# A change to a kernel

A Trainium2 kernel in raw Bass. Each change is traced through the code before it is run; then its result is given, and at the end why.

## The inputs

From the reference program:

~~~python
kernel_name = 'mk_adaln_d2_jaxref_r8_7abfa1'
~~~

The reference program's inputs, by name, type and shape:

~~~text
L0_attn_x: float32 [1, 1024, 256]
L0_attn_Wq: float32 [256, 256]
L0_attn_bq: float32 [256]
L0_attn_Wk: float32 [256, 256]
L0_attn_bk: float32 [256]
L0_attn_Wv: float32 [256, 256]
L0_attn_bv: float32 [256]
L0_attn_Wg: float32 [256, 256]
L0_attn_bg: float32 [256]
L0_attn_Wo: float32 [256, 256]
L0_attn_bo: float32 [256]
L0_ffn_gate_W_packed: int32 [2048, 128]
L0_ffn_gate_scales: float32 [2048, 8]
L0_ffn_up_W_packed: int32 [2048, 128]
L0_ffn_up_scales: float32 [2048, 8]
L0_ffn_down_W_packed: int32 [256, 1024]
L0_ffn_down_scales: float32 [256, 64]
L0_c: float32 [1, 256]
L0_wmod: float32 [256, 1536]
L1_attn_Wq: float32 [256, 256]
L1_attn_bq: float32 [256]
L1_attn_Wk: float32 [256, 256]
L1_attn_bk: float32 [256]
L1_attn_Wv: float32 [256, 256]
L1_attn_bv: float32 [256]
L1_attn_Wo: float32 [256, 256]
L1_attn_bo: float32 [256]
L1_ffn_ln1_w: float32 [256]
L1_ffn_ln2_w: float32 [256]
L1_ffn_Wq: float32 [256, 256]
L1_ffn_Wk: float32 [256, 256]
L1_ffn_Wv: float32 [256, 256]
L1_ffn_Wo: float32 [256, 256]
L1_ffn_A: float32 [256, 16]
L1_ffn_B: float32 [16, 1024]
L1_ffn_W_in_base: float32 [1024, 256]
L1_ffn_W_up_base: float32 [1024, 256]
L1_ffn_W_down: float32 [256, 1024]
L1_c: float32 [1, 256]
L1_wmod: float32 [256, 1536]
~~~

## The kernel

This version passes the check below. Parts that the changes do not touch are left out, as marked.

~~~python
from contextlib import ExitStack
import numpy as np
import concourse.bass as bass
from concourse import mybir
ALU = mybir.AluOpType
ACT = mybir.ActivationFunctionType
AX = mybir.AxisListType.X
F32 = mybir.dt.float32
F32R = mybir.dt.float32r
BF16 = mybir.dt.bfloat16
I32 = mybir.dt.int32
U16 = mybir.dt.uint16
P = 128
T = 1024
D = 256
H = 16
DH = D // H
NT = T // P
KC = D // P
HALF = 512
NH = T // HALF
# ... lines 22 to 26 left out
VW = P + 8
# ... lines 28 to 33 left out
ROWMAX_LAG = 6
def p1_width(qt, ch):
    return min(HALF, (qt + 1) * P - ch * HALF)
def p2_cols(c, kt):
    q0 = max(kt * P, c * HALF)
# ... lines 39 to 45 stand in the diff
    holder = [None] * RING
    total = H * len(P1)
    def in_ring(what, i):
        nonlocal used
        b = used % RING
# ... lines 51 to 66 left out
    for i in range(steps + 1):
# ... lines 68 to 77 left out
        if i >= 1:
            g, s = divmod(i - 1, len(P2))
            c, kt = P2[s]
            if kt == 4 * c + 3:
                order.append(("copy", 2 * g + c))
# ... lines 83 to 87 left out
def build(nc, a, out):
    ctx = ExitStack()
    with ctx:
# ... lines 91 to 94 left out
        def overlay(*groups):
            made, most, size = [], 0, {F32: 4, F32R: 4, I32: 4, BF16: 2, U16: 2}
            for group in groups:
                with ExitStack() as e:
                    made.append([e.enter_context(nc.sbuf_tensor(*x)) for x in group])
                most = max(most, sum(int(np.prod(x[1][1:])) * size[x[2]] for x in group))
            sb("hold_" + groups[0][0][0], [P, most // 4], F32)
            return made
        x = sb("x", [P, NT, D])
        xn = sb("xn", [P, NT, D])
        y = xn[:, :, :].rearrange("p a b -> p (a b)").rearrange("p (c t) -> p c t", c=KC)
        rest = xn[:, 0:4, :].rearrange("p a b -> p (a b)").rearrange("p (c t) -> p c t", c=2)
        att = xn
# ... lines 108 to 116 stand in the diff
            [("wmod1", [P, KC, 1536], F32)],
            [("parts", [P, 2, 3, T], BF16), ("vp", [P, NT, H, 32], F32)],
            [("b_hi", [P, F1], F32R), ("m_hi", [P, T], F32R)])
        raw = sb("raw", [P, 4, KC, D])
        pk = "packed"
        (packed, wf_hi, wf_lo, wd, nib, sgn, dbl, r16, gl, it, it_hi, it_lo), _l0, (nat,), (qr, kr) = overlay(
            [(pk, [P, 3 * F0], I32), ("wf_hi", [P, 2, 6 * P], F32R), ("wf_lo", [P, 2, 6 * P], F32R),
             ("wd", [P, 2, 6 * P], F32), ("nib", [P, 2, 3 * P], U16), ("sgn", [P, 2, 3 * P], U16),
             ("dbl", [P, 2, 3 * P], BF16), ("r16", [P, 3 * P], U16), ("gl", [P, 2, HALF], F32),
             ("it", [P, 2, HALF], F32), ("it_hi", [P, 2, HALF], F32R), ("it_lo", [P, 2, HALF], F32R)],
            [("packed_", [P, 3 * F0], I32), ("v1", [P, NT, 2, VW], F32), ("g", [P, NT, D], F32),
             ("qT", [P, KC, T], F32), ("cum", [P, 4, 2, VW], F32), ("km", [P, 2, 2, VW], F32)],
# ... lines 129 to 134 stand in the diff
        osb = t1
        (bqk0, bv0, bg0), (rb,) = overlay(
            [("bqk0", [P, 2 * D], F32), ("bv0", [P, D], F32), ("bg0", [P, D], F32)],
            [("rb", [P, T], F32)])
        bqk1 = sb("bqk1", [P, 2 * D])
        rope_c = sb("rope_c", [P, 2, NT, DH])
# ... lines 141 to 159 left out
        bd = sb("bd", [P, VW])
# ... lines 161 to 173 left out
        woa = sb("woa", [P, KC, 96])
        b_raw = sb("b_raw", [P, F1])
        psum = ctx.enter_context(nc.psum_tensor("psum", [P, 8, HALF], F32))
        bank = [psum[:, i, :] for i in range(8)]
        scr = nc.dram_tensor("parts_scratch", [4, P, 3, T], BF16, kind="Internal").ap()
        names = """ld_x ld_vec ld_wmod0 ld_wmod0b ld_raw0 ld_bias ld_rope ld_packed ld_scales ld_wmod1
            ld_raw1 ld_raw2 ld_a ld_b
            idz ident_ok const_ok vp_ones kr_ones a_rep_ok b_zero
            silu_c mod_mm mod_cp mod_1 mod_2 mod_ok vec_t vec_ok s4 nib_ok
            wt_t wt_hi wt_lo
            ln_stats ln_mv ln_ve ln_sd ln_rs ln_xn ln_t ln_f ln_hi ln_hl
            pj vj qk_b v_b g_b rp_t1 rp_t2 rp_add el_ex el_f sg
            q_t q_e kv kmd cu oc cd cr ca att_w
            att_t at_e wo_m ysem bt x_upd
            qt sp_h sp_r sp_m sp_l pw qr_ld0 qr_ld1 vp_e
            p1_s p1_mx m_max m_step m_t m_c m_ld0 m_ld1 s2 ex pv ob ot at_r
            u_t ss_ok ss_ve ss_sd ss_rs dg rb_m rb_ok a_f a_hi_s woa_m woa_ok ab
# ... lines 191 to 193 left out
        S = {n: sem(n) for n in names}
        block = ctx.enter_context(nc.Block())
        @block.sync
        def _(sp):
            def load(dst, src, s):
                sp.dma_start(dst, src).then_inc(S[s], 16)
# ... lines 200 to 230 left out
            for i, n in enumerate("qkvo"):
                load(raw[:, i], a[f"L1_attn_W{n}"].rearrange("(o p) k -> p o k", p=P), "ld_raw1")
            load(a_nat[:, :, :], a["L1_ffn_A"].rearrange("(o p) r -> p o r", p=P), "ld_a")
            sp.wait_ge(S["b_zero"], 1)
            for i in range(3):
                load(b_raw[32 * i:32 * i + R, :], a["L1_ffn_B"], "ld_b")
            sp.wait_ge(S["mod_mm"], 2)
            load(wmod1[:, :, :], a["L1_wmod"].rearrange("(c p) n -> p c n", p=P), "ld_wmod1")
            sp.wait_ge(S["wt_t"], 9)
            for i, n in enumerate("qkvo"):
                load(raw[:, i], a[f"L1_ffn_W{n}"].rearrange("(o p) k -> p o k", p=P), "ld_raw2")
            def spread(l, w2):
# ... lines 243 to 249 stand in the diff
                    sp.dma_start(dst[DH * slot:DH * (slot + 1), 8 * dt:8 * dt + 8, :],
                                 scr[w2, :, part, :].rearrange("(h d) t -> d h t", d=DH)
                                 ).then_inc(S[f"qr_ld{dt}"], 16)
            def row_max(l, h):
                n = H * l + h
                sp.wait_ge(S["m_c"], n + 1)
                sp.dma_start(qr[PARTS_ROWS:PARTS_ROWS + 3, h, :], m3T[0:3 * NT, h % 2, :]
                             ).then_inc(S[f"m_ld{h % 2}"], 16)
            for l in range(2):
                for w2 in range(4):
                    spread(l, w2)
                for h in range(H):
                    row_max(l, h)
            sp.wait_ge(S["s2"], 2 * 2 * GROUPS * len(P2))
            sp.wait_ge(S["p1_s"], 2 * H * len(P1))
# ... lines 265 to 271 left out
            for v in range(4):
                sp.wait_ge(S["x_upd"], 12 + v + 1)
                sp.dma_start(xout[:, 2 * v:2 * v + 2, :], x[:, 2 * v:2 * v + 2, :]).then_inc(S["out_done"], 16)
            sp.wait_ge(S["out_done"], 64)
        @block.tensor
        def _(pe):
            def mm3(dst, st_hi, st_lo, mv_hi, mv_lo, first, last):
                pe.matmul(dst, st_hi, mv_hi, start=first, stop=False)
                pe.matmul(dst, st_hi, mv_lo, start=False, stop=False)
                return pe.matmul(dst, st_lo, mv_hi, start=False, stop=last)
            def weight(i, src, split_before=0):
                b = bank[WT_BANK[i]]
                if split_before:
                    pe.wait_ge(S["wt_lo"], split_before)
                for kc in range(KC):
                    for o in range(KC):
                        m = pe.transpose(b[:, kc * D + o * P:kc * D + (o + 1) * P],
                                         src[:, o, kc * P:(kc + 1) * P], ident[:, :])
                m.then_inc(S["wt_t"], 1)
            def layer_norm(n):
                for u in range(4):
                    half, dt = divmod(u, 2)
                    pe.wait_ge(S["ln_xn"], 8 * n + 4 * half + 4)
                    if n == 1 and u == 3:
                        pe.wait_ge(S["mod_cp"], 4)
                    for j in range(4):
                        m = pe.transpose(bank[u][:, j * P:(j + 1) * P],
                                         xn[:, 4 * half + j, dt * P:(dt + 1) * P], ident[:, :])
                    m.then_inc(S["ln_t"], 1)
            def token_major(t, dst, c0, c1):
                for kc in range(KC):
                    m = mm3(dst, h_hi[:, kc, t * P:(t + 1) * P], h_lo[:, kc, t * P:(t + 1) * P],
                            w_hi[:, kc, c0:c1], w_lo[:, kc, c0:c1], kc == 0, kc == KC - 1)
# ... lines 305 to 312 left out
                    m.then_inc(S["att_t"], 1)
            def out_projection(k):
                for u in range(4):
                    half, dt = divmod(u, 2)
# ... lines 317 to 323 stand in the diff
                for v in range(4):
                    pe.wait_ge(S["ysem"], 4 * r + 2 * (v // 2) + 2)
                    if v >= 2:
                        pe.wait_ge(S["x_upd"], 4 * r + v - 1)
# ... lines 328 to 350 left out
            def mlp_in(f, n):
# ... lines 352 to 358 left out
                tok = slice(half * HALF, (half + 1) * HALF)
                for kc in range(KC):
                    w = slice(kc * P, (kc + 1) * P)
                    m = mm3(bank[4][:, :], wf_hi[:, b, w], wf_lo[:, b, w], h_hi[:, kc, tok], h_lo[:, kc, tok],
                            kc == 0, kc == KC - 1 and f == 0)
                if f == 1:
                    m = pe.matmul(bank[4][:, :], b_hi[0:96, i * P:(i + 1) * P], m_hi[0:96, tok],
# ... lines 366 to 369 left out
                for kc in range(KC):
                    w = slice(2 * P + kc * P, 2 * P + (kc + 1) * P)
                    m = mm3(bank[5][:, :], wf_hi[:, b, w], wf_lo[:, b, w], h_hi[:, kc, tok], h_lo[:, kc, tok],
                            kc == 0, kc == KC - 1)
# ... lines 374 to 396 left out
            def modulation(wmod, l, b, j):
                for kc in range(KC):
                    m = pe.matmul(bank[b][:, j:j + 1], wmod[:, kc, j * P:(j + 1) * P], silc[:, l, kc:kc + 1],
                                  start=kc == 0, stop=kc == KC - 1)
# ... lines 401 to 407 left out
            for i in range(4):
                weight(i, raw0[:, i], max(i - 1, 0))
            layer_norm(0)
            weight(4, raw0[:, 4], 3)
            pe.wait_ge(S["mod_cp"], 1)
            pe.wait_ge(S["wt_lo"], 4)
            pe.wait_ge(S["ld_wmod0b"], 16)
            pe.wait_ge(S["ln_f"], 4)
            for t in range(NT):
                pe.wait_ge(S["ln_hl"], 2 * (t // 4) + 2)
                if t == 1:
                    pe.wait_ge(S["wt_hi"], 5)
# ... lines 420 to 426 left out
            def q_transpose(t):
                pe.wait_ge(S["el_f"], t + 1)
                if t >= 2:
                    pe.wait_ge(S["q_e"], t - 1)
                elif t == 0:
                    pe.wait_ge(S["ln_f"], 4)
                for dt in range(KC):
                    m = pe.transpose(bank[t % 2][:, dt * P:(dt + 1) * P], qk[:, t, dt * P:(dt + 1) * P], ident[:, :])
                m.then_inc(S["q_t"], 1)
            def kv_chunk(c):
# ... lines 437 to 448 stand in the diff
                t, r = divmod(c, 2)
                rows = slice(CHUNK * r, CHUNK * (r + 1))
                pe.wait_ge(S["cu"], c + 1)
                pe.wait_ge(S["q_e"], t + 1)
                if r == 0 and t >= 2:
                    pe.wait_ge(S["ca"], t - 1)
                for f in range(2):
                    m = pe.matmul(bank[4 + t % 2][rows, f * VW:(f + 1) * VW],
                                  qT[:, f, c * CHUNK:(c + 1) * CHUNK], cum[:, c % 4, f, :], start=True, stop=True)
                m.then_inc(S["oc"], 1)
            pe.wait_ge(S["const_ok"], 1)
            pe.wait_ge(S["v_b"], 8)
            pe.wait_ge(S["g_b"], 8)
# ... lines 462 to 467 stand in the diff
                        pe.wait_ge(S["ld_wmod1"], 16)
# ... lines 469 to 500 stand in the diff
            pe.wait_ge(S["wt_lo"], 7)
            pe.wait_ge(S["wt_hi"], 9)
            for t in range(NT):
                pe.wait_ge(S["ln_hl"], 8 + 2 * (t // 4) + 2)
# ... lines 505 to 510 left out
            for w in range(8):
# ... lines 512 to 515 left out
                for j in range(4):
                    c0 = is_k * D + dt * P
                    m = pe.transpose(bank[w % 4][:, j * P:(j + 1) * P], qk[:, 4 * half + j, c0:c0 + P], ident[:, :])
                m.then_inc(S["qt"], 1)
            def attention(l):
# ... lines 521 to 524 left out
                def bank_free(before):
                    if before is None:
# ... lines 527 to 530 left out
                    elif what == "rowmax":
# ... lines 532 to 534 left out
                for what, i, *at in ORDER:
                    if what == "max":
# ... lines 537 to 544 left out
                        m = pe.matmul(b[:, 0:w], qr[0:PARTS_ROWS, h, qt * P:(qt + 1) * P],
                                      kr[0:PARTS_ROWS, h, ch * HALF:ch * HALF + w], start=True, stop=not diag)
# ... lines 547 to 549 left out
                    elif what == "rowmax":
# ... lines 551 to 556 left out
                    elif what == "score":
# ... lines 558 to 573 left out
                    elif what == "value":
# ... lines 575 to 581 left out
                        for j in range(2 * at[0], 2 * at[0] + 2):
                            m = pe.matmul(bank[3][32 * j:32 * j + 32, q0 - c * HALF:q0 - c * HALF + w],
                                          vp[:, kt, 4 * gp + j, :], pt[:, n % 4, j % 2, 0:w],
                                          start=kt == 0, stop=kt == 4 * c + 3)
                        m.then_inc(S["pv"], 1)
                    elif what == "out":
                        n = 8 * l + i
                        pe.wait_ge(S["ob"], n + 1)
                        bank_free(at[1])
                        for j in range(4):
                            m = pe.transpose(bank[at[0]][:, j * P:(j + 1) * P], osb[:, n % 2, j * P:(j + 1) * P], ident[:, :])
                        m.then_inc(S["ot"], 1)
# ... lines 594 to 611 stand in the diff
            for v in range(4):
                pe.wait_ge(S["ln_f"], 12 + 2 * (v // 2) + 2)
                for j in range(2):
                    for dt in range(KC):
                        m = pe.transpose(bank[4 + v][:, j * D + dt * P:j * D + (dt + 1) * P],
                                         hT[:, dt, (2 * v + j) * P:(2 * v + j + 1) * P], ident[:, :])
# ... lines 618 to 622 left out
            for w in range(8):
# ... lines 624 to 627 left out
                tok = slice(half * HALF, (half + 1) * HALF)
                for kc in range(KC):
                    c0 = is_k * D + dt * P
                    m = mm3(bank[w % 4][:, :], w_hi[:, kc, c0:c0 + P], w_lo[:, kc, c0:c0 + P],
                            h_hi[:, kc, tok], h_lo[:, kc, tok], kc == 0, kc == KC - 1)
# ... lines 633 to 636 left out
                    pe.wait_ge(S["vp_e"], 8 + t - 1)
                token_major(t, bank[5 + 2 * (t % 2)][:, 0:D], 512, 768).then_inc(S["vj"], 1)
            attention(1)
            attention_transposes(2)
            for half in range(2):
# ... lines 642 to 648 stand in the diff
                pe.wait_ge(S["h_ok"], 2 * half + 2)
                tok = slice(half * HALF, (half + 1) * HALF)
                for kc in range(KC):
                    m = mm3(bank[4 + half][0:96, :], a_hi[:, kc, :], a_lo[:, kc, :], h_hi[:, kc, tok], h_lo[:, kc, tok],
                            kc == 0, kc == KC - 1)
# ... lines 654 to 656 left out
            pe.wait_ge(S["at_e"], 12)
# ... lines 658 to 661 left out
        def _(act):
            def weight_hi(i, dst, off):
                act.wait_ge(S["wt_t"], i + 1)
                act.copy(dst[:, :, off:off + D], bank[WT_BANK[i]][:, :].rearrange("p (c k) -> p c k", c=KC)
                         ).then_inc(S["wt_hi"], 1)
# ... lines 667 to 669 left out
            def layer_norm_mod(n):
                l, second = divmod(n, 2)
                act.wait_ge(S["mod_ok"], (1, 2, 3, 3)[n])
                for u in range(4):
                    half, dt = divmod(u, 2)
                    act.wait_ge(S["ln_t"], 4 * n + u + 1)
                    act.activation(hT[:, dt, half * HALF:(half + 1) * HALF], bank[u][:, :], ACT.Identity,
                                   scale=onep[:, l, 6 * second + 2 + dt:6 * second + 3 + dt],
                                   bias=mod[:, l, 6 * second + dt:6 * second + dt + 1]).then_inc(S["ln_f"], 1)
            def attention_out(k):
# ... lines 680 to 686 stand in the diff
                        q = act.copy(dst, b[:, :])
                    q.then_inc(S["at_e"], 1)
            def projected(k):
                act.wait_ge(S["mod_ok"], k + 2)
                for u in range(4):
                    half, dt = divmod(u, 2)
                    act.wait_ge(S["wo_m"], 4 * k + u + 1)
                    act.activation(y[:, dt, half * HALF:(half + 1) * HALF], bank[2 + u][:, :], ACT.Identity,
                                   scale=gate[:, k, 4 + dt:5 + dt], bias=gbo[:, k, dt:dt + 1]).then_inc(S["ysem"], 1)
            def v_copy(l):
                for t in range(NT):
                    act.wait_ge(S["vj"], 8 * (l + 1) + t + 1)
                    if l == 0 and t == 0:
                        act.wait_ge(S["vp_ones"], 1)
                    act.copy(vp[:, t, :, 0:DH], bank[5 + 2 * (t % 2)][:, 0:D].rearrange("p (h d) -> p h d", h=H)
                             ).then_inc(S["vp_e"], 1)
            def split(l):
# ... lines 704 to 718 stand in the diff
            def attention(l):
                for what, i, *at in ORDER:
                    if what == "score":
                        gp, s = divmod(i, len(P2))
# ... lines 723 to 728 left out
                        act.activation(pt[:, n % 4, :, 0:w], psum[:, b:b + 2, 0:w], ACT.Exp, scale=0.25
                                       ).then_inc(S["ex"], 1)
                    elif what == "rowmax":
# ... lines 732 to 735 left out
                        act.copy(m3T[0:3 * NT, i % 2, :], bank[at[0]][:, :].bitcast(BF16)[0:3 * NT, 0:P]
                                 ).then_inc(S["m_c"], 1)
                    elif what == "copy":
# ... lines 739 to 743 left out
                        act.copy(osb[:, n % 2, :], bank[3][:, :]).then_inc(S["ob"], 1)
            def mlp_weights_hi(f, i):
# ... lines 746 to 748 left out
                for k, (b, c0, c1) in enumerate([(6, 0, 512), (7, 512, 768)]):
                    act.wait_ge(S["wf_t"], 2 * n + k + 1)
                    act.copy(wf_hi[:, i % 2, c0:c1], bank[b][:, 0:c1 - c0]).then_inc(S["wf_h"], 1)
            def mlp(f, func):
                units = 2 * FC[f]
                for n in range(units + 1):
                    N = 2 * FC_BASE[f] + n
                    if n < units:
# ... lines 757 to 763 left out
                        act.copy(it_hi[:, N % 2, :], it[:, N % 2, :]).then_inc(S["it_h"], 1)
# ... lines 765 to 767 left out
            act.copy(vec[:, :, :], bank[4][:, 0:7 * KC].rearrange("p (i c) -> p i c", c=KC)).then_inc(S["vec_ok"], 1)
# ... lines 769 to 771 left out
            for i in range(4):
                weight_hi(i, w_hi, i * D)
            layer_norm_mod(0)
            weight_hi(4, woT[0], 0)
            for t in range(NT):
                act.wait_ge(S["rp_add"], t + 1)
                act.activation(t1[:, t % 2, :], qk[:, t, :], ACT.Exp, bias=minus1[:, :]).then_inc(S["el_ex"], 1)
            act.wait_ge(S["g_b"], 8)
            act.activation(g[:, :, :], g[:, :, :], ACT.Sigmoid).then_inc(S["sg"], 1)
            for t in range(NT):
                act.wait_ge(S["q_t"], t + 1)
# ... lines 783 to 796 stand in the diff
                half, dt = divmod(u, 2)
                act.activation(y[:, dt, half * HALF:(half + 1) * HALF], bank[u][:, :], ACT.Identity,
                               scale=gate[:, 0, 10 + dt:11 + dt]).then_inc(S["ysem"], 1)
            layer_norm_std(2)
            layer_norm_mod(2)
            v_copy(0)
# ... lines 803 to 813 stand in the diff
                act.wait_ge(S["u_t"], t // 2 + 1)
                if t >= 2:
                    act.wait_ge(S["ss_ok"], t - 1)
                act.activation(t2[:, t % 2, 0:D], bank[4 + t // 2][:, (t % 2) * D:(t % 2 + 1) * D], ACT.Square,
# ... lines 818 to 820 left out
            for half in range(2):
                act.wait_ge(S["rb_m"], half + 1)
                act.copy(rb[:, half * HALF:(half + 1) * HALF], bank[4 + half][:, :]).then_inc(S["rb_ok"], 1)
            for u in range(4):
                half, dt = divmod(u, 2)
                act.wait_ge(S["a_f"], u + 1)
                act.copy(h_hi[:, dt, half * HALF:(half + 1) * HALF], t2[:, u % 2, :]).then_inc(S["a_hi_s"], 1)
# ... lines 828 to 831 left out
            for u in range(4):
                half, dt = divmod(u, 2)
                act.wait_ge(S["h_f"], u + 1)
                act.copy(h_hi[:, dt, half * HALF:(half + 1) * HALF], t2[:, u % 2, :]).then_inc(S["h_hi_s"], 1)
# ... lines 836 to 840 left out
            for u in range(4):
                half, dt = divmod(u, 2)
                act.wait_ge(S["fs"], u + 1)
                act.activation(y[:, dt, half * HALF:(half + 1) * HALF], hT[:, dt, half * HALF:(half + 1) * HALF],
                               ACT.Identity, scale=gate[:, 1, 10 + dt:11 + dt]).then_inc(S["ysem"], 1)
        @block.vector
        def _(ve_):
            dve = ve_
            def weight_lo(i, n, off):
# ... lines 850 to 862 stand in the diff
                dve.wait_ge(S["ln_mv"], 8 * n + 8)
                dve.tensor_scalar(ve[:, :], mv[:, :, 1], 1e-5, None, ALU.add).then_inc(S["ln_ve"], 1)
                dve.wait_ge(S["ln_sd"], n + 1)
                dve.reciprocal(rs[:, :], sd[:, :]).then_inc(S["ln_rs"], 1)
                dve.wait_ge(S["ln_rs"], n + 1)
                for t in range(NT):
                    dve.tensor_scalar(xn[:, t, :], x[:, t, :], mv[:, t, 0:1], rs[:, t:t + 1],
                                      ALU.subtract, ALU.mult).then_inc(S["ln_xn"], 1)
            def halves(n):
                for u in range(5):
                    if u < 4:
                        half, dt = divmod(u, 2)
                        dve.wait_ge(S["ln_f"], 4 * n + u + 1)
                        tok = slice(half * HALF, (half + 1) * HALF)
                        dve.tensor_copy(h_hi[:, dt, tok], hT[:, dt, tok]).then_inc(S["ln_hi"], 1)
                    if u >= 1:
                        half, dt = divmod(u - 1, 2)
                        dve.wait_ge(S["ln_hi"], 4 * n + u)
                        tok = slice(half * HALF, (half + 1) * HALF)
                        dve.tensor_tensor(h_lo[:, dt, tok], hT[:, dt, tok], h_hi[:, dt, tok].bitcast(F32),
                                          ALU.subtract).then_inc(S["ln_hl"], 1)
# ... lines 884 to 911 left out
            def rope_cos(l, t):
# ... lines 913 to 915 left out
                dve.tensor_tensor(t1[:, t % 2, :].rearrange("p (h d) -> p h d", d=DH),
                                  qk[:, t, :].rearrange("p (h d) -> p h d", d=DH),
                                  rope_c[:, l, t, :].unsqueeze(1).to_broadcast([P, 2 * H, DH]), ALU.mult
                                  ).then_inc(S["rp_t1"], 1)
            def rope_add(l, t):
                dve.wait_ge(S["rp_t1"], 8 * l + t + 1)
                dve.wait_ge(S["rp_t2"], 8 * l + t + 1)
                dve.scalar_tensor_tensor(qk[:, t, :], t1[:, t % 2, :], 1.0 - l, t2[:, t % 2, :], ALU.add, ALU.add
                                         ).then_inc(S["rp_add"], 1)
            def update(r):
                dve.wait_ge(S["ln_xn"], 8 * (r + 1))
                for v in range(4):
# ... lines 928 to 933 stand in the diff
                        n, half = divmod(w, 2)
                        dve.wait_ge(S["sp_h"], 8 * l + w + 1)
# ... lines 936 to 949 stand in the diff
                        n = H * len(P1) * l + i
                        h, (qt, ch) = i // len(P1), P1[i % len(P1)]
                        dve.wait_ge(S["p1_s"], n + 1)
                        if i % len(P1) == 0 and H * l + h >= 2:
# ... lines 954 to 961 left out
                    elif what == "out":
# ... lines 963 to 973 left out
            def dequantise_bits(i):
                g2 = packed[:, 0:2 * F0].bitcast(U16).rearrange("p (m f k two) -> p m f k two", m=2, f=FC[0], two=2)
                d2 = packed[:, 2 * F0:3 * F0].bitcast(U16).rearrange("p (o f k two) -> p o f k two", o=2, f=FC[0], two=2)
                if i >= 1:
                    dve.wait_ge(S["w_sc"], i)
                dve.tensor_scalar(r16[:, 0:2 * P].rearrange("p (m k) -> p m k", m=2), g2[:, :, i, :, 0], 255, None,
                                  ALU.bitwise_and)
                dve.tensor_scalar(r16[:, 2 * P:3 * P].rearrange("p (o k) -> p o k", o=2), d2[:, :, i, :, 0], 255,
                                  None, ALU.bitwise_and).then_inc(S["dq"], 1)
                dve.wait_ge(S["dq"], 5 * i + 1)
                for k, s in enumerate((6, 2)):
                    dve.tensor_scalar(nib[:, k, :], r16[:, :], s, 0x1C0, ALU.logical_shift_left, ALU.bitwise_and)
                for k, s in enumerate((12, 8)):
                    q = dve.tensor_scalar(sgn[:, k, :], r16[:, :], s, 0x8000, ALU.logical_shift_left,
                                          ALU.bitwise_and)
                q.then_inc(S["dq"], 1)
            def dequantise_value(i):
                dve.wait_ge(S["dq"], 5 * i + 2)
                dve.tensor_scalar(nib[:, :, :], nib[:, :, :], 0x3E00, None, ALU.bitwise_or).then_inc(S["dq"], 1)
                dve.wait_ge(S["dq"], 5 * i + 3)
                dve.tensor_scalar(dbl[:, :, :], nib[:, :, :].bitcast(BF16), 2.0, -0.25, ALU.mult, ALU.add
                                  ).then_inc(S["dq"], 1)
                dve.wait_ge(S["dq"], 5 * i + 4)
                dve.tensor_tensor(dbl[:, :, :], dbl[:, :, :], nib[:, :, :].bitcast(BF16), ALU.min
                                  ).then_inc(S["dq"], 1)
                dve.wait_ge(S["dq"], 5 * i + 5)
                dve.tensor_tensor(nib[:, :, :], dbl[:, :, :].bitcast(U16), sgn[:, :, :], ALU.bitwise_or
                                  ).then_inc(S["nib_ok"], 1)
            def mlp_weights_lo(f, i):
# ... lines 1003 to 1005 left out
                for k, (b, c0, c1) in enumerate([(6, 0, 512), (7, 512, 768)]):
                    dve.wait_ge(S["wf_h"], 2 * n + k + 1)
                    dve.tensor_tensor(wf_lo[:, i % 2, c0:c1], bank[b][:, 0:c1 - c0],
                                      wf_hi[:, i % 2, c0:c1].bitcast(F32), ALU.subtract).then_inc(S["wf_l"], 1)
            def mlp(f):
                units = 2 * FC[f]
                for n in range(units):
# ... lines 1013 to 1017 left out
                    dve.tensor_tensor(it[:, N % 2, :], bank[5][:, :], gl[:, N % 2, :], ALU.mult).then_inc(S["it_s"], 1)
                    if n % 2 == 0 and n // 2 + 1 < FC[f]:
                        mlp_weights_lo(f, n // 2 + 1)
                    if f == 0 and n // 2 + 2 < FC[f]:
# ... lines 1022 to 1027 stand in the diff
                weight_lo(i, i, i * D)
            halves(0)
            dve.wait_ge(S["ld_bias"], 96)
            dve.wait_ge(S["ld_rope"], 32)
            dve.memset(v1[:, :, :, P:VW], 1.0)
            def elu_add(t):
                dve.wait_ge(S["el_ex"], t + 1)
                dve.scalar_tensor_tensor(qk[:, t, :], t1[:, t % 2, :], 1.0, qk[:, t, :], ALU.min, ALU.max
                                         ).then_inc(S["el_f"], 1)
            for s in range(NT + 2):
                if s < NT:
                    dve.wait_ge(S["pj"], s + 1)
                    dve.tensor_tensor(qk[:, s, :], bank[4 + 2 * (s % 2)][:, :], bqk0[:, :], ALU.add
# ... lines 1041 to 1043 left out
                if s < NT:
                    dve.wait_ge(S["vj"], s + 1)
                    vg = bank[5 + 2 * (s % 2)]
                    dve.tensor_tensor(v1[:, s, :, 0:P], vg[:, 0:D].rearrange("p (f k) -> p f k", f=2),
                                      bv0[:, :].rearrange("p (f k) -> p f k", f=2), ALU.add).then_inc(S["v_b"], 1)
                    dve.tensor_tensor(g[:, s, :], vg[:, D:2 * D], bg0[:, :], ALU.add).then_inc(S["g_b"], 1)
# ... lines 1050 to 1062 stand in the diff
                                  ).then_inc(S["ca"], 1)
            modulation_copy(1, 0, 3, 4, 12)
# ... lines 1065 to 1074 stand in the diff
                    if c >= 4:
# ... lines 1076 to 1083 stand in the diff
            dve.wait_ge(S["ld_scales"], 64)
# ... lines 1085 to 1101 stand in the diff
            layer_norm(2)
            halves(2)
            for s in range(NT + 1):
                if s < NT:
                    dve.wait_ge(S["pj"], 8 + s + 1)
                    dve.tensor_tensor(qk[:, s, :], bank[4 + 2 * (s % 2)][:, :], bqk1[:, :], ALU.add
                                      ).then_inc(S["qk_b"], 1)
                    rope_cos(1, s)
                if s >= 1:
# ... lines 1111 to 1120 stand in the diff
            dve.reciprocal(rs[:, :], sd[:, :]).then_inc(S["ss_rs"], 1)
            dve.wait_ge(S["ss_rs"], 1)
            for t in range(NT):
                dve.tensor_scalar(t1[:, t // 4, (t % 4) * P:(t % 4 + 1) * P], ident[:, :], rs[:, t:t + 1], None, ALU.mult
                                  ).then_inc(S["dg"], 1)
            def scaled(w, f_sem, hi_sem, ok_sem, ok_base):
                for u in range(5):
                    if u < 4:
                        half, dt = divmod(u, 2)
                        tok = slice(half * HALF, (half + 1) * HALF)
# ... lines 1131 to 1133 left out
                        dve.scalar_tensor_tensor(t2[:, u % 2, :], hT[:, dt, tok], vec[:, w, dt:dt + 1], rb[:, tok],
                                                 ALU.mult, ALU.mult).then_inc(S[f_sem], 1)
                    if u >= 1:
                        half, dt = divmod(u - 1, 2)
                        tok = slice(half * HALF, (half + 1) * HALF)
                        dve.wait_ge(S[hi_sem], u)
                        dve.tensor_tensor(h_lo[:, dt, tok], t2[:, (u - 1) % 2, :], h_hi[:, dt, tok].bitcast(F32),
                                          ALU.subtract).then_inc(S[ok_sem], 1)
# ... lines 1142 to 1148 left out
            dve.tensor_tensor(a_lo[:, :, :], a_rep[:, :, :], a_hi[:, :, :].bitcast(F32), ALU.subtract
# ... lines 1150 to 1153 left out
            dve.tensor_tensor(b_hi[32:64, :], b_raw[32:64, :], b_hi[32:64, :].bitcast(F32), ALU.subtract
                              ).then_inc(S["bst"], 1)
            for half in range(2):
                tok = slice(half * HALF, (half + 1) * HALF)
# ... lines 1158 to 1162 left out
                dve.tensor_copy(m_hi[0:96, tok], t2[0:96, half, :]).then_inc(S["mm_h"], 1)
                dve.wait_ge(S["mm_h"], half + 1)
                dve.tensor_tensor(m_hi[64:96, tok], t2[64:96, half, :], m_hi[64:96, tok].bitcast(F32), ALU.subtract
# ... lines 1166 to 1169 left out
            for u in range(4):
                half, dt = divmod(u, 2)
                tok = slice(half * HALF, (half + 1) * HALF)
                dve.tensor_tensor(hT[:, dt, tok], bank[u][:, :], hT[:, dt, tok], ALU.add).then_inc(S["fs"], 1)
            update(3)
        @block.gpsimd
        def _(pool):
# ... lines 1177 to 1188 left out
            pool.affine_select(out=bd[:, P:VW], in_=bd[:, P:VW], compare_op=ALU.is_ge, fill=0.0, base=0,
# ... lines 1190 to 1195 left out
            pool.affine_select(out=bd[:, P:VW], in_=bd[:, P:VW], compare_op=ALU.is_ge, fill=0.0, base=DH - 1,
# ... lines 1197 to 1199 left out
            def rope_sin(l, t):
# ... lines 1201 to 1203 left out
                for i in range(2):
                    if l == 0:
                        v = [z.rearrange("p (h j two) -> p h two j", h=2 * H, two=2) for z in (t2[:, t % 2, :], qk[:, t, :])]
                        s = rope_s[:, l, t, :].rearrange("p (j two) -> p two j", two=2)[:, i, :]
                    else:
                        v = [z.rearrange("p (h two j) -> p h two j", h=2 * H, two=2) for z in (t2[:, t % 2, :], qk[:, t, :])]
# ... lines 1210 to 1222 left out
            for t in range(NT):
                pool.wait_ge(S["ca"], t + 1)
                pool.tensor_tensor(att[:, t, :], att[:, t, :], g[:, t, :], ALU.mult).then_inc(S["att_w"], 1)
            def mlp(f):
# ... lines 1227 to 1242 left out
                for n in range(2 * FC[f]):
# ... lines 1244 to 1247 left out
                    pool.tensor_tensor(it_lo[:, N % 2, :], it[:, N % 2, :], it_hi[:, N % 2, :].bitcast(F32),
                                       ALU.subtract).then_inc(S["it_l"], 1)
# ... lines 1250 to 1259 left out
            def attention(l):
                for what, i, *at in ORDER:
                    if what == "max" and i % len(P1) == len(P1) - 1:
# ... lines 1263 to 1270 left out
                        pool.tensor_tensor(mr[:, :], m8[:, b, :], m3[:, b, 0, :], ALU.subtract).then_inc(S["m_step"], 1)
# ... lines 1272 to 1274 left out
                        pool.tensor_tensor(m3[:, b, 2, :], mr[:, :], m3[:, b, 1, :], ALU.subtract
# ... lines 1276 to 1279 left out
def rope_tables():
    f = np.float32
    cos, sin = np.zeros((2, T, DH), f), np.zeros((2, T, DH), f)
    inv = (f(1.0) / np.power(f(10000.0), np.arange(0, DH, 2, dtype=f) / f(DH))).astype(f)
    ang = np.arange(T, dtype=f)[:, None] * inv[None, :]
# ... lines 1285 to 1287 left out
    ang = np.arange(1, T + 1, dtype=f)[:, None] * theta[None, :]
# ... lines 1289 to 1297 left out
def kernel(**inputs):
# ... lines 1299 to 1309 left out
    out = nc.dram_tensor("out_0", (1, T, D), _mybir.dt.float32, kind="ExternalOutput").ap()
# ... lines 1311 to 1313 left out
~~~

## The check

Each version is built for the chip and then run in the instruction-level simulator with its race detector on. The run must end, and the outputs must be finite and agree with the reference within bounds. A version can fail by a data race, a semaphore race, a deadlock, NaN or inf, wrong values, a read of memory that it has not written, or a refusal by the build. The simulator fills memory that was never written with NaN and refuses most reads of bytes that still belong to an earlier tile.

## Change 1, to the kernel above

~~~diff
--- before.py
+++ after.py
@@ -39,7 +39,8 @@
     return q0, (c + 1) * HALF - q0
 def is_diag(c, kt):
     return kt // 4 == c
-WT_BANK = (6, 7, 6, 7, 6, 4, 5, 4, 5, 4, 5, 6)
+WT_BANK = (6, 7, 6, 7, 6, 6, 7, 0, 1, 6, 7, 0)
+KV_BANK = (2, 3, 6)
 RING = 3
 def attention_order():
     order, done, used = [], 0, 0
@@ -108,9 +109,11 @@
         hT = sb("hT", [P, KC, T])
         h_hi = sb("h_hi", [P, KC, T], F32R)
         h_lo = sb("h_lo", [P, KC, T], F32R)
-        (w_hi, w_lo), (attT,) = overlay(
+        (w_hi, w_lo), (attT2,), (parts2,) = overlay(
             [("w_hi", [P, KC, 1024], F32R), ("w_lo", [P, KC, 1024], F32R)],
-            [("attT", [P, KC, T], F32)])
+            [("attT", [P, KC, T], F32)],
+            [("parts2", [P, 2, 3, T], BF16)])
+        attT = (hT, hT, attT2)
         woT = [sb(f"woT{i}", [P, KC, D]) for i in range(2)]
         (wmod0, raw0), (wmod1,), (parts, vp), (b_hi, m_hi) = overlay(
             [("wmod0", [P, KC, 1536], F32), ("raw0", [P, 5, KC, D], F32)],
@@ -129,6 +132,7 @@
             [("nat", [P, 3 * F0], F32)],
             [("qr", [P, H, T], BF16), ("kr", [P, H, T], BF16)])
         _, v1, g, qT, cum, km = _l0
+        part_sets = [parts[:, 0], parts[:, 1], parts2[:, 0], parts2[:, 1]]
         (qk,), (pt,) = overlay([("qk", [P, NT, 2 * D], F32)], [("pt", [P, 4, 2, HALF], F32)])
         t1 = sb("t1", [P, 2, HALF])
         t2 = sb("t2", [P, 2, HALF])
@@ -243,7 +247,7 @@
                 dt, is_k = divmod(w2, 2)
                 n = 4 * l + w2
                 sp.wait_ge(S["sp_l"], 2 * (n + 1))
-                sp.dma_start(scr[w2], parts[:, w2 % 2]).then_inc(S["pw"], 16)
+                sp.dma_start(scr[w2], part_sets[w2][:, :, :]).then_inc(S["pw"], 16)
                 sp.wait_ge(S["pw"], 16 * (n + 1))
                 dst, order = (kr, (1, 1, 2, 2, 0, 1)) if is_k else (qr, (0, 1, 0, 1, 0, 2))
                 for slot, part in enumerate(order):
@@ -317,7 +321,7 @@
                     pe.wait_ge(S["at_e"], 4 * k + 2 * half + 2)
                     for kc in range(KC):
                         m = pe.matmul(bank[2 + u][:, :], woT[k][:, kc, dt * P:(dt + 1) * P],
-                                      attT[:, kc, half * HALF:(half + 1) * HALF],
+                                      attT[k][:, kc, half * HALF:(half + 1) * HALF],
                                       start=kc == 0, stop=kc == KC - 1)
                     m.then_inc(S["wo_m"], 1)
             def update(r):
@@ -437,12 +441,12 @@
                 t, r = divmod(c, 2)
                 rows = slice(CHUNK * r, CHUNK * (r + 1))
                 pe.wait_ge(S["el_f"], t + 1)
-                if c == 2:
+                if c == 3:
                     pe.wait_ge(S["cu"], 1)
-                elif c > 2:
-                    pe.wait_ge(S["kmd"], c - 2)
+                elif c > 3:
+                    pe.wait_ge(S["kmd"], c - 3)
                 for f in range(2):
-                    m = pe.matmul(bank[2 + c % 2][:, f * VW:(f + 1) * VW],
+                    m = pe.matmul(bank[KV_BANK[c % 3]][:, f * VW:(f + 1) * VW],
                                   qk[rows, t, D + f * P:D + (f + 1) * P], v1[rows, t, f, :], start=True, stop=True)
                 m.then_inc(S["kv"], 1)
             def out_chunk(c):
@@ -462,6 +466,7 @@
             pe.wait_ge(S["mod_cp"], 2)
             q_transpose(0)
             kv_chunk(0)
+            kv_chunk(1)
             for c in range(16):
                 if c % 2 == 0 and c >= 4:
                     if c == 4:
@@ -469,32 +474,34 @@
                     m = modulation(wmod1, 1, 7, (c - 4) // 2)
                     if c == 14:
                         m.then_inc(S["mod_mm"], 1)
-                if c + 1 < 16:
-                    if (c + 1) % 2 == 0:
-                        q_transpose((c + 1) // 2)
-                    kv_chunk(c + 1)
+                if c + 2 < 16:
+                    if c % 2 == 0:
+                        q_transpose(c // 2 + 1)
+                    kv_chunk(c + 2)
                 out_chunk(c)
             pe.wait_ge(S["q_e"], 8)
             pe.wait_ge(S["mod_cp"], 3)
             attention_transposes(0)
+            pe.wait_ge(S["ld_raw1"], 64)
+            for i in range(2):
+                pe.wait_ge(S["at_e"], i + 1)
+                weight(5 + i, raw[:, i])
             pe.wait_ge(S["ca"], 8)
             out_projection(0)
+            pe.wait_ge(S["wt_lo"], 6)
             update(0)
             pe.wait_ge(S["x_upd"], 4)
             mlp_weights(0, 0)
-            pe.wait_ge(S["ld_raw1"], 64)
-            for i in range(2):
+            for i in range(2, 4):
                 weight(5 + i, raw[:, i])
             for j in range(6, 12):
                 m = modulation(wmod1, 1, 3, j)
             m.then_inc(S["mod_mm"], 1)
+            pe.wait_ge(S["wt_lo"], 7)
+            pe.wait_ge(S["wt_hi"], 9)
             layer_norm(1)
-            for i in range(2, 4):
-                weight(5 + i, raw[:, i], 4 + i - 1)
             pe.wait_ge(S["ln_f"], 8)
             pe.wait_ge(S["ln_hl"], 8)
-            pe.wait_ge(S["wt_lo"], 7)
-            pe.wait_ge(S["wt_hi"], 9)
             mlp(0)
             update(1)
             layer_norm(2)
@@ -594,18 +601,22 @@
                 pe.wait_ge(S["p1_mx"], H * len(P1) * (l + 1))
             attention(0)
             attention_transposes(1)
+            pe.wait_ge(S["ld_raw2"], 64)
+            for i in range(2):
+                pe.wait_ge(S["at_e"], 4 + i + 1)
+                weight(9 + i, raw[:, i])
             out_projection(1)
+            pe.wait_ge(S["wt_lo"], 9)
             update(2)
-            pe.wait_ge(S["x_upd"], 12)
-            pe.wait_ge(S["ld_raw2"], 64)
-            for i in range(3):
-                weight(9 + i, raw[:, i])
+            weight(11, raw[:, 2])
             pe.wait_ge(S["a_rep_ok"], 2)
             for kc in range(KC):
                 for o in range(KC):
-                    m = pe.matmul(bank[7][:, kc * 96:(kc + 1) * 96], raw[:, 3, o, kc * P:(kc + 1) * P],
+                    m = pe.matmul(bank[1][:, kc * 96:(kc + 1) * 96], raw[:, 3, o, kc * P:(kc + 1) * P],
                                   a_rep[:, o, :], start=o == 0, stop=o == KC - 1)
             m.then_inc(S["woa_m"], 1)
+            pe.wait_ge(S["wt_lo"], 10)
+            pe.wait_ge(S["woa_ok"], 1)
             layer_norm(3)
             pe.wait_ge(S["wt_lo"], 10)
             pe.wait_ge(S["woa_ok"], 1)
@@ -642,7 +653,7 @@
                 pe.wait_ge(S["at_e"], 8 + 2 * half + 2)
                 for kc in range(KC):
                     m = pe.matmul(bank[2 + half][0:96, :], woa[:, kc, :],
-                                  attT[:, kc, half * HALF:(half + 1) * HALF], start=kc == 0, stop=kc == KC - 1)
+                                  attT[2][:, kc, half * HALF:(half + 1) * HALF], start=kc == 0, stop=kc == KC - 1)
                 m.then_inc(S["z_m"], 1)
             pe.wait_ge(S["ab"], 2)
             for half in range(2):
@@ -680,7 +691,7 @@
                 for u in range(4):
                     half, dt = divmod(u, 2)
                     act.wait_ge(S["att_t"], 4 * k + u + 1)
-                    b, dst = bank[(6, 7, 0, 1)[u]], attT[:, dt, half * HALF:(half + 1) * HALF]
+                    b, dst = bank[(6, 7, 0, 1)[u]], attT[k][:, dt, half * HALF:(half + 1) * HALF]
                     if k == 1:
                         q = act.activation(dst, b[:, :], ACT.Identity, bias=vec[:, 3, dt:dt + 1])
                     else:
@@ -704,15 +715,15 @@
                 def middle(w):
                     act.wait_ge(S["sp_r"], 8 * l + w + 1)
                     n, half = divmod(w, 2)
-                    act.copy(parts[:, n % 2, (1, 2)[n % 2], half * HALF:(half + 1) * HALF], rest[:, w % 2, :]
+                    act.copy(part_sets[n][:, (1, 2)[n % 2], half * HALF:(half + 1) * HALF], rest[:, w % 2, :]
                              ).then_inc(S["sp_m"], 1)
                 for w in range(9):
                     if w < 8:
                         n, half = divmod(w, 2)
                         act.wait_ge(S["qt"], 8 * l + w + 1)
-                        if 4 * l + n >= 2:
-                            act.wait_ge(S["pw"], 16 * (4 * l + n - 1))
-                        act.copy(parts[:, n % 2, (0, 1)[n % 2], half * HALF:(half + 1) * HALF], bank[w % 4][:, :]
+                        if l == 1:
+                            act.wait_ge(S["pw"], 16 * (n + 1))
+                        act.copy(part_sets[n][:, (0, 1)[n % 2], half * HALF:(half + 1) * HALF], bank[w % 4][:, :]
                                  ).then_inc(S["sp_h"], 1)
                     if w >= 1:
                         middle(w - 1)
@@ -783,14 +794,14 @@
                 act.copy(qT[:, :, t * P:(t + 1) * P], bank[t % 2][:, 0:D].rearrange("p (c k) -> p c k", c=KC)
                          ).then_inc(S["q_e"], 1)
             attention_out(0)
+            for i in range(2):
+                weight_hi(5 + i, w_hi, i * D)
             projected(0)
             mlp_weights_hi(0, 0)
-            for i in range(2):
-                weight_hi(5 + i, w_hi, i * D)
+            weight_hi(7, w_hi, 2 * D)
+            weight_hi(8, woT[1], 0)
             layer_norm_std(1)
             layer_norm_mod(1)
-            weight_hi(7, w_hi, 2 * D)
-            weight_hi(8, woT[1], 0)
             mlp(0, ACT.Gelu_apprx_tanh)
             act.wait_ge(S["fdn"], 2 * FC[0])
             for u in range(4):
@@ -803,11 +814,12 @@
             split(0)
             attention(0)
             attention_out(1)
+            for i in range(2):
+                weight_hi(9 + i, w_hi, i * D)
             projected(1)
-            for i in range(3):
-                weight_hi(9 + i, w_hi, i * D)
+            weight_hi(11, w_hi, 2 * D)
             act.wait_ge(S["woa_m"], 1)
-            act.copy(woa[:, :, :], bank[7][:, 0:192].rearrange("p (c k) -> p c k", c=KC)).then_inc(S["woa_ok"], 1)
+            act.copy(woa[:, :, :], bank[1][:, 0:192].rearrange("p (c k) -> p c k", c=KC)).then_inc(S["woa_ok"], 1)
             layer_norm_std(3)
             layer_norm_mod(3)
             for t in range(NT):
@@ -850,13 +862,14 @@
                 dve.wait_ge(S["wt_hi"], i + 1)
                 dve.tensor_tensor(w_lo[:, :, off:off + D], bank[WT_BANK[i]][:, :].rearrange("p (c k) -> p c k", c=KC),
                                   w_hi[:, :, off:off + D].bitcast(F32), ALU.subtract).then_inc(S["wt_lo"], 1)
-            def layer_norm(n):
-                for t in range(NT):
+            def layer_norm_stats(n, t0):
+                for t in range(t0, t0 + 2):
                     if n == 0:
                         dve.wait_ge(S["ld_x"], 32)
                     else:
                         dve.wait_ge(S["x_upd"], 4 * (n - 1) + t // 2 + 1)
                     dve.bn_stats(stats[:, t, :], x[:, t, :]).then_inc(S["ln_stats"], 1)
+            def layer_norm(n):
                 for t in range(NT):
                     dve.wait_ge(S["ln_stats"], 8 * n + t + 1)
                     dve.bn_aggr(mv[:, t, :], stats[:, t, :]).then_inc(S["ln_mv"], 1)
@@ -928,6 +941,10 @@
                     dve.wait_ge(S["bt"], 4 * r + v + 1)
                     dve.tensor_tensor(x[:, 2 * v:2 * v + 2, :], bank[6 + v % 2][:, :].rearrange("p (t d) -> p t d", t=2),
                                       x[:, 2 * v:2 * v + 2, :], ALU.add).then_inc(S["x_upd"], 1)
+                    if r < 3 and v >= 1:
+                        layer_norm_stats(r + 1, 2 * v - 2)
+                if r < 3:
+                    layer_norm_stats(r + 1, 6)
             def split(l):
                 for w in range(9):
                     if w < 8:
@@ -936,14 +953,14 @@
                         if w >= 2:
                             dve.wait_ge(S["sp_l"], 8 * l + w - 1)
                         dve.tensor_tensor(rest[:, w % 2, :], bank[w % 4][:, :],
-                                          parts[:, n % 2, (0, 1)[n % 2], half * HALF:(half + 1) * HALF], ALU.subtract
+                                          part_sets[n][:, (0, 1)[n % 2], half * HALF:(half + 1) * HALF], ALU.subtract
                                           ).then_inc(S["sp_r"], 1)
                     if w >= 1:
                         n, half = divmod(w - 1, 2)
                         tok = slice(half * HALF, (half + 1) * HALF)
                         dve.wait_ge(S["sp_m"], 8 * l + w)
-                        dve.tensor_tensor(parts[:, n % 2, (2, 0)[n % 2], tok], rest[:, (w - 1) % 2, :],
-                                          parts[:, n % 2, (1, 2)[n % 2], tok], ALU.subtract).then_inc(S["sp_l"], 1)
+                        dve.tensor_tensor(part_sets[n][:, (2, 0)[n % 2], tok], rest[:, (w - 1) % 2, :],
+                                          part_sets[n][:, (1, 2)[n % 2], tok], ALU.subtract).then_inc(S["sp_l"], 1)
             def attention(l):
                 for what, i, *at in ORDER:
                     if what == "max":
@@ -1022,6 +1039,8 @@
                         (dequantise_bits, dequantise_value)[n % 2](n // 2 + 2)
             dve.memset(mx[:, :, :, :], -3.0e38)
             dve.memset(ones[:, :], 1.0)
+            for t0 in range(0, NT, 2):
+                layer_norm_stats(0, t0)
             layer_norm(0)
             modulation_first()
             for i in range(4):
@@ -1050,13 +1069,20 @@
                     rope_cos(0, s)
                 if 1 <= s <= NT:
                     rope_add(0, s - 1)
-            def normalise(t):
+            def denominators(t):
                 dve.wait_ge(S["oc"], 2 * t + 2)
+                if t:
+                    dve.wait_ge(S["cr"], t)
                 b = bank[4 + t % 2][:, 0:2 * VW].rearrange("p (f e) -> p f e", f=2)
                 dve.tensor_scalar(rc[:, 0, :, :], b[:, :, P:VW], 1e-6, None, ALU.add).then_inc(S["cd"], 1)
+            def reciprocals(t):
                 dve.wait_ge(S["cd"], t + 1)
+                if t:
+                    dve.wait_ge(S["ca"], t)
                 dve.reciprocal(rc[:, 1, :, :], rc[:, 0, :, :]).then_inc(S["cr"], 1)
+            def normalise(t):
                 dve.wait_ge(S["cr"], t + 1)
+                b = bank[4 + t % 2][:, 0:2 * VW].rearrange("p (f e) -> p f e", f=2)
                 dve.tensor_tensor(att[:, t, :].rearrange("p (f h d) -> p f h d", f=2, h=8),
                                   b[:, :, 0:P].rearrange("p f (h d) -> p f h d", h=8),
                                   rc[:, 1, :, :].unsqueeze(3).to_broadcast([P, 2, 8, DH]), ALU.mult
@@ -1065,10 +1091,15 @@
             dve.wait_ge(S["const_ok"], 1)
             for c in range(16):
                 dve.wait_ge(S["kv"], c + 1)
-                b = bank[2 + c % 2][:, 0:2 * VW].rearrange("p (f e) -> p f e", f=2)
+                b = bank[KV_BANK[c % 3]][:, 0:2 * VW].rearrange("p (f e) -> p f e", f=2)
+                tile = (c - 3) // 2 if c >= 3 and c % 2 == 1 else None
+                if tile is not None:
+                    denominators(tile)
                 dst = cum[:, 0, :, :] if c == 0 else km[:, c % 2, :, :]
                 dve.tensor_tensor(dst, b, bd[:, :].unsqueeze(1).to_broadcast([P, 2, VW]), ALU.mult
                                   ).then_inc(S["cu" if c == 0 else "kmd"], 1)
+                if tile is not None:
+                    reciprocals(tile)
                 if c > 0:
                     dve.wait_ge(S["kmd"], c)
                     dve.wait_ge(S["cu"], c)
@@ -1076,8 +1107,10 @@
                         dve.wait_ge(S["oc"], c - 3)
                     dve.tensor_tensor(cum[:, c % 4, :, :], cum[:, (c - 1) % 4, :, :], km[:, c % 2, :, :], ALU.add
                                       ).then_inc(S["cu"], 1)
-                if c >= 3 and c % 2 == 1:
-                    normalise((c - 3) // 2)
+                if tile is not None:
+                    normalise(tile)
+            denominators(7)
+            reciprocals(7)
             normalise(7)
             modulation_copy(2, 1, 7, 0, 6)
             modulation_rest(0)
@@ -1085,17 +1118,18 @@
             dve.tensor_scalar(scales[:, :, :, :], scales[:, :, :, :], 4.0, None, ALU.mult).then_inc(S["s4"], 1)
             dve.wait_ge(S["ld_packed"], 48)
             dve.wait_ge(S["att_w"], 8)
+            dequantise_bits(0)
+            dequantise_value(0)
             for i in range(2):
-                dequantise_bits(i)
-                dequantise_value(i)
+                weight_lo(5 + i, 4 + i, i * D)
+            dequantise_bits(1)
+            dequantise_value(1)
             update(0)
             layer_norm(1)
             modulation_copy(3, 1, 3, 6, 12)
+            weight_lo(7, 6, 2 * D)
             mlp_weights_lo(0, 0)
-            for i in range(2):
-                weight_lo(5 + i, 4 + i, i * D)
             halves(1)
-            weight_lo(7, 6, 2 * D)
             modulation_rest(1)
             mlp(0)
             update(1)
@@ -1111,10 +1145,11 @@
                     rope_add(1, s - 1)
             split(0)
             attention(0)
+            for i in range(2):
+                weight_lo(9 + i, 7 + i, i * D)
             update(2)
             layer_norm(3)
-            for i in range(3):
-                weight_lo(9 + i, 7 + i, i * D)
+            weight_lo(11, 9, 2 * D)
             dve.wait_ge(S["ss_ok"], 8)
             dve.tensor_scalar(ve[:, :], ss[:, :], 1.0 / D, 1e-6, ALU.mult, ALU.add).then_inc(S["ss_ve"], 1)
             dve.wait_ge(S["ss_sd"], 1)
~~~

### Trace

1. Hunks in order.
- `WT_BANK` changes entries 5..11 to 6,7,0,1,6,7,0; `KV_BANK = (2, 3, 6)` is new.
- `parts2` ([P,2,3,T] BF16) joins the overlay of `w_hi`, `w_lo`; `attT` becomes `(hT, hT, attT2)`.
- `part_sets` has four sets, the last two in `parts2`; `spread` reads `part_sets[w2]`.
- `out_projection` reads `attT[k]`; `kv_chunk` uses three banks, and chunks are issued two ahead.
- Weights 5..8 and 9..11, the `woa` product (bank 1) and their waits move on PE, ACT and DVE.
- `split` on ACT and DVE uses `part_sets[n]`; the l=1 wait is `pw >= 16*(n+1)`.
- `layer_norm_stats` is split off into `update`; `normalise` splits in three with `cr` and `ca` waits.

2. kv chunks: are banks reused safely? c=0,1,2 use banks 2,3,6. c=3 waits `cu >= 1`, which follows the read of bank 2. c=4 waits `kmd >= 1`, the read of chunk 1's bank 3. c=5 waits `kmd >= 2`, chunk 2's bank 6. c=15 waits `kmd >= 12`, and chunk 12 used bank 2. Before c=2, bank 6 held projection output; PE has waited `v_b >= 8`, and DVE issues `qk_b` of tile s before `v_b` of tile s, each in DVE's in-order queue. The next user, `attention_transposes(0)`, stands behind `mod_cp >= 3`, produced by DVE after `normalise(7)`.

3. Does the new DVE order deadlock? At c=3, `denominators(0)` waits `oc >= 2`, that is `out_chunk(1)`. On PE that stands after `kv_chunk(3)`, which needs `cu >= 1`; `out_chunk(1)` needs `cu >= 2`, given at DVE c=1. At c=9, tile 3 waits `oc >= 8`: `out_chunk(7)` needs `cu >= 8` (DVE c=7) and `kv_chunk(9)` needs `kmd >= 6`. `out_chunk(6)` needs `ca >= 2`, given at c=5. At the end, `oc >= 16` needs `out_chunk(15)`, with `cu >= 16` from c=15. No cycle. The `rc` overwrite is held by `cr >= t` and `ca >= t`.

4. `attT` in `hT`: is `hT` free? For k=0, `halves(0)` has read all of it before the projections of tiles 4 to 7, since PE waits `ln_hl >= 4` there. `layer_norm_mod(1)` rewrites it after ACT's `projected(0)` waited `wo_m` up to 4. k=1 is alike with `halves(2)`. Both operands of the matmul stay F32, and SBUF is a legal source.

5. Weights 5..8: bank 6 is written by `att_t` unit 0 and `at_e >= 1` precedes weight 5; `at_e >= 2` precedes weight 6. `update(0)` reuses 6 and 7 behind `wt_lo >= 6`; DVE gives 5 and 6 before `update(0)`. Weights 7 and 8 use banks 0 and 1, read under `at_e >= 4`, waited in `out_projection(0)`. `layer_norm(1)` transposes into them behind `wt_lo >= 7` and `wt_hi >= 9`. ACT issues both hi copies before `layer_norm_std(1)`, and DVE reaches `weight_lo(7, 6, ...)` after `modulation_copy(3...)`, whose `mod_mm` comes from PE before those waits. No circle.

6. Weights 9..11: `wt_lo` counts are 7 before, then 8, 9, 10. PE waits 9 ahead of `update(2)`, whose banks are 6 and 7; `weight(11)` goes to bank 0 and `woa` to bank 1, both read under `at_e >= 8`. `layer_norm(3)` waits `wt_lo >= 10` and `woa_ok >= 1`. Consistent.

7. Statistics: in `update(r)` at v=1, t=0,1 wait `x_upd >= 4r+1`, already given by this queue at v=0. The last pair waits `4r+4`. `stats` readers of the earlier norm completed under `ln_mv` waits. Closed.

8. `parts2` in layer call l=0. The overlay starts all groups at one base. `w_hi` takes 2*1024*4 = 8192 bytes, `w_lo` the next 8192, and `parts2` takes 2*3*1024*2 = 12288. Can a split write hit weights still to be read? For l=0, the `qt` transposes read `qk` and follow all `token_major` calls on PE. The Trainium skill's TensorE page says matmuls complete in program order, so `qt >= 1` implies the weight reads have ended. Later `weight_hi(9, w_hi, 0)` overwrites `parts2`; the scratch DMA's `pw >= 64` precedes the qr/kr loads that attention(0) needs. Ordered.

9. The same question for l=1. Here PE's `for w in range(8)` is not transposes:
`m = mm3(bank[w % 4][:, :], w_hi[:, kc, c0:c0 + P], w_lo[:, kc, c0:c0 + P], ...)` with `c0 = is_k * D + dt * P`. Its weights are live through w=7, and `token_major(t, ..., 512, 768)` with `vj` reads columns 512:768 of them after that loop.
ACT at w=4: n=2, half=0. It waits `qt >= 8*1+4+1 = 13` and `pw >= 16*3 = 48`, the latter a layer-0 count long since reached. It then executes `act.copy(part_sets[2][:, 0, 0:512], ...)`.
That target is `parts2[:, 0, 0, 0:512]`, bytes 0..1023 of the overlay. As `w_hi[:, 0, ...]` these are columns 0..255, the whole kc=0 row of the q weights.

10. Does anything keep PE w=5 clear of that write? By `spread`, n=2 means dt=1, is_k=0, so w=5 reads `w_hi[:, 0, 128:256]`, bytes 512..1023. The four lines at the head of the PE loop (624-627) are left out. Whatever they hold, ACT waits only for w=4's product; w=5 can already be streaming. A PE wait that put w=5 after the copy would make it read BF16 parts in place of weights, so no wait on PE's side can repair it. Ahead of that copy, ACT's printed waits contain none on this loop's w=7 or on the `vj` after it.

11. Further overlap: `middle(4)` writes part 1 of set 2, half 0, bytes 2048..3071, columns 512:768 of `w_hi` at kc=0, which are the V weights. Set 3 begins at byte 6144 and its parts reach into `w_lo` at 8192. PE's `token_major` for all eight tiles still reads these. In the earlier layout the two `parts` sets lay in the `wmod1` overlay, apart from `w_hi`, so this exposure is new.

12. Other places: `attention_out(2)` writes `attT2` over `w_hi` only after attention(1), when the projections are done. The n=0,1 sets at l=1 wait `pw >= 16` and `>= 32`, correct for reuse of the layer-0 data.

13. Weighing: steps 2 to 8 close. The fault is in `split(1)`: ACT's and DVE's writes to `parts2` overlap PE's pending reads of `w_hi` and `w_lo`, with no semaphore between them. It would also spoil the values, but the race detector meets the unordered pair first. The forecast is a data race.

Verdict before the run: it fails with a data race (chance of passing: 4 in 100).

### Result

The version failed with a data race.

~~~text
RaceCondition: Single-core race (core 0)
WRITE(parts2) without proper synchronization with prior op READ(w_hi) which is PE instruction #2167, but this WRITE is only synchronized with PE instructions through #2165.
Prior Instruction I-3284 :  PE Matmult out=[dt.float32@psum_set+512:[[4096, 128], [1, 512]]] in=[dt.float32r@h_lo_set+512:[[2048, 128], [1, 512]], dt.float32r@w_hi_set+128:[[2048, 128], [1, 128]]] start_tensor_calc=False stop_tensor_calc=False tile_size=(128, 128) tile_position=(0, 0) 
Current Instruction I-6068 : ACT TensorCopy wait:S[pw]>=48 out=[dt.bfloat16@parts2_set:[[6144, 128], [1, 512]]] in=[dt.float32@psum_set:[[4096, 128], [1, 512]]]  update:S[sp_h]++1
~~~

## Trying a fix

Step 9 found it: ACT I-6068, held by `pw>=48`, writes `parts2` while PE #2167 reads `w_hi_set+128`; ACT has synchronized through #2165. Layer 1 must avoid the live weights; its four sets can alternate in `parts` under the newer `pw` counts, which also covers step 11's writes.

~~~diff
--- before.py
+++ after.py
@@ -133,5 +133,6 @@
             [("qr", [P, H, T], BF16), ("kr", [P, H, T], BF16)])
         _, v1, g, qT, cum, km = _l0
-        part_sets = [parts[:, 0], parts[:, 1], parts2[:, 0], parts2[:, 1]]
+        part_sets = [[parts[:, 0], parts[:, 1], parts2[:, 0], parts2[:, 1]],
+                     [parts[:, 0], parts[:, 1], parts[:, 0], parts[:, 1]]]
         (qk,), (pt,) = overlay([("qk", [P, NT, 2 * D], F32)], [("pt", [P, 4, 2, HALF], F32)])
         t1 = sb("t1", [P, 2, HALF])
@@ -248,5 +249,5 @@
                 n = 4 * l + w2
                 sp.wait_ge(S["sp_l"], 2 * (n + 1))
-                sp.dma_start(scr[w2], part_sets[w2][:, :, :]).then_inc(S["pw"], 16)
+                sp.dma_start(scr[w2], part_sets[l][w2][:, :, :]).then_inc(S["pw"], 16)
                 sp.wait_ge(S["pw"], 16 * (n + 1))
                 dst, order = (kr, (1, 1, 2, 2, 0, 1)) if is_k else (qr, (0, 1, 0, 1, 0, 2))
@@ -716,5 +717,5 @@
                     act.wait_ge(S["sp_r"], 8 * l + w + 1)
                     n, half = divmod(w, 2)
-                    act.copy(part_sets[n][:, (1, 2)[n % 2], half * HALF:(half + 1) * HALF], rest[:, w % 2, :]
+                    act.copy(part_sets[l][n][:, (1, 2)[n % 2], half * HALF:(half + 1) * HALF], rest[:, w % 2, :]
                              ).then_inc(S["sp_m"], 1)
                 for w in range(9):
@@ -723,6 +724,6 @@
                         act.wait_ge(S["qt"], 8 * l + w + 1)
                         if l == 1:
-                            act.wait_ge(S["pw"], 16 * (n + 1))
-                        act.copy(part_sets[n][:, (0, 1)[n % 2], half * HALF:(half + 1) * HALF], bank[w % 4][:, :]
+                            act.wait_ge(S["pw"], 16 * (n + 3))
+                        act.copy(part_sets[l][n][:, (0, 1)[n % 2], half * HALF:(half + 1) * HALF], bank[w % 4][:, :]
                                  ).then_inc(S["sp_h"], 1)
                     if w >= 1:
@@ -954,5 +955,5 @@
                             dve.wait_ge(S["sp_l"], 8 * l + w - 1)
                         dve.tensor_tensor(rest[:, w % 2, :], bank[w % 4][:, :],
-                                          part_sets[n][:, (0, 1)[n % 2], half * HALF:(half + 1) * HALF], ALU.subtract
+                                          part_sets[l][n][:, (0, 1)[n % 2], half * HALF:(half + 1) * HALF], ALU.subtract
                                           ).then_inc(S["sp_r"], 1)
                     if w >= 1:
@@ -960,6 +961,6 @@
                         tok = slice(half * HALF, (half + 1) * HALF)
                         dve.wait_ge(S["sp_m"], 8 * l + w)
-                        dve.tensor_tensor(part_sets[n][:, (2, 0)[n % 2], tok], rest[:, (w - 1) % 2, :],
-                                          part_sets[n][:, (1, 2)[n % 2], tok], ALU.subtract).then_inc(S["sp_l"], 1)
+                        dve.tensor_tensor(part_sets[l][n][:, (2, 0)[n % 2], tok], rest[:, (w - 1) % 2, :],
+                                          part_sets[l][n][:, (1, 2)[n % 2], tok], ALU.subtract).then_inc(S["sp_l"], 1)
             def attention(l):
                 for what, i, *at in ORDER:
~~~

Layer 1 no longer touches `parts2`, so `w_hi` and `w_lo` stay intact. Its third set waits `pw >= 80`, the first layer-1 scratch write, and its fourth waits 96. Those need `sp_l` 10 and 12, given after `middle(1)` and `middle(3)`, both issued earlier, so no cycle arises. Space is unchanged. The remaining risk is another fault behind this late message, among the moved weights or the tail; the printed counts close. Chance of passing: 88 in 100.

The patched version passed the check.

The pass confirms that the layer-1 sets can alternate in `parts` under `pw` 80 and 96 without a race or deadlock in the simulator; the patched version was not run on a chip. It cures the fault, since no layer-1 access touches `parts2`. It gives up the four separate sets in layer 1, so sets 2 and 3 wait again for scratch reads. Counts 48 and 64 for sets 0 and 1 exceed the 16 and 32 that reuse needs. No hunk was tested alone.

## Why change 1 failed

Two names laid over the same bytes need an order between the last access through one and the first write through the other; the overlap follows from the `overlay` call, and the message's race rule applies to it. Before the change both sets lay in `parts`, outside the overlay of `w_hi` and `w_lo`, and a wait on `pw` guarded their reuse. A chip would be harmed: the architecture page of the Trainium skill calls unsynced concurrent access to one memory a real hazard.

The trace in hindsight. The forecast was right. Steps 9 and 10 decided it and hold. Step 10 left lines 624-627 unread but argued correctly that no PE wait there could cure the overlap. Step 2 leaned on which `modulation_copy` call yields `mod_cp` 3, a body not printed. The further overlaps of step 11, on the V columns and `w_lo`, are real by the arithmetic, and the patched version has none of them, since its l=1 sets 2 and 3 are in `parts`. Its pass, with the kv banks, statistics, weights and `attT` moves kept, supports steps 2 to 8 in the simulator.

To carry over. When a scratch buffer is overlaid on weights and reused by a helper called once per pass, check every call: here the l=0 call followed the last weight read, while the l=1 call wrote while its own projection loop still read them.
